# A change to a kernel

A Trainium2 kernel in Tile for eight cores. Each change is traced through the code before it is run; then its result is given, and at the end why.

## The inputs

From the reference program:

~~~python
kernel_name = 'mk_prb_d1_jaxref_r4_1b7da6'
~~~

The reference program's inputs, by name, type and shape, before any split over the cores:

~~~text
L0_attn_hidden_states: bfloat16 [1, 2048, 1024]
L0_attn_in_proj_w: bfloat16 [10304, 1024]
L0_attn_conv_weight: bfloat16 [6144, 4]
L0_attn_conv_bias: bfloat16 [6144]
L0_attn_dt_bias: bfloat16 [64]
L0_attn_A_log: bfloat16 [64]
L0_attn_D: bfloat16 [64]
L0_attn_norm_weight: bfloat16 [4096]
L0_attn_out_proj_w: bfloat16 [1024, 4096]
L0_ffn_W_base: bfloat16 [1024, 1024]
L0_ffn_b_base: bfloat16 [1024]
L0_ffn_W_router: bfloat16 [8, 1024]
L0_ffn_A: bfloat16 [8, 16, 1024]
L0_ffn_B: bfloat16 [8, 1024, 16]
~~~

## The kernel

This version passes the check below.

~~~python
import concourse.bass as bass
import concourse.tile as tile
from concourse import mybir
from concourse.masks import make_identity
BF = mybir.dt.bfloat16
F32 = mybir.dt.float32
ALU = mybir.AluOpType
ACT = mybir.ActivationFunctionType
ALL = ("core_a", "core_b", "hbm")
RG = [list(range(8))]
L = 2048
DM = 1024
W = 512
NW = L // W
T = W // 8
Q = 128
NQ = W // Q
KT = DM // 128
NT = 6
EPS = 1e-5
PIECES = [(0, 0, 4), (1, 0, 4), (2, 0, 4), (3, 0, 2), (3, 2, 1), (3, 3, 1)]
LOADS = {0: [4], 1: [5], 2: [6, 7], 3: [8], 5: [9], 6: [10, 11], 7: [12, 13], 9: [14], 10: [15]}
EARLY = {6: [10], 8: [12], 10: [15]}
DIFF_AT = {0: [4], 1: [5], 2: [6], 3: [7], 4: [8], 5: [9], 7: [11], 8: [13], 9: [14]}
EXP_AT = {0: [2], 1: [3, 4], 2: [5], 4: [6], 5: [7, 8], 6: [9, 10], 8: [11], 9: [12, 13], 10: [14, 15]}
NSEM = NW + 2 + 2 * len(PIECES)
EXPS, SILU = "natural_log_exp_and_others", "silu_and_others"
def input_shard_spec():
    return {
        "L0_attn_A_log": (ALL,),
        "L0_attn_D": (ALL,),
        "L0_attn_norm_weight": (ALL,),
        "L0_attn_out_proj_w": (None, ALL),
        "L0_ffn_W_base": (ALL, None),
        "L0_ffn_b_base": (ALL,),
        "L0_ffn_B": (None, ALL, None),
    }
def kernel(tc, ins, outs):
    nc = tc.nc
    V, S, P, PE, SP = nc.vector, nc.scalar, nc.gpsimd, nc.tensor, nc.sync
    hs = ins["L0_attn_hidden_states"]
    in_w = ins["L0_attn_in_proj_w"]
    cw, cb = ins["L0_attn_conv_weight"], ins["L0_attn_conv_bias"]
    out = outs[0]
    pid = SP.partition_id()
    from contextlib import ExitStack
    with ExitStack() as es:
        const = es.enter_context(tc.sbuf_pool(name="const", bufs=1))
        keep = es.enter_context(tc.sbuf_pool(name="keep", bufs=1))
        xn = [keep.tile([128, 8, KT, T], BF, name=f"xn{w}") for w in range(NW)]
        recv = [keep.tile([128, 8, NQ, 128], BF, name=f"recv{w}") for w in range(2)]
        g0 = keep.tile([128, 8, KT, T], BF, name="g0")
        hwt_all = keep.tile([128, 8, NW, T], BF, name="hwt_all")
        rdt = keep.tile([128, 8, 2, 8], F32, name="rdt")
        wo = keep.tile([128, 4, DM], BF, name="wo")
        wbt = keep.tile([128, KT + 1, 128], BF, name="wbt")
        resb = keep.tile([128, NW * NQ, 128], BF, name="resb")
        ps = es.enter_context(tc.psum_pool(name="ps", bufs=1))
        def bank(name, tag, dtype=F32, shape=None, bufs=1):
            return ps.tile(shape or [128, 512], dtype, name=name, tag=tag, bufs=bufs)
        ident = const.tile([128, 128], BF, name="ident")
        make_identity(nc, ident[:])
        identf = const.tile([128, 128], F32, name="identf")
        make_identity(nc, identf[:])
        one = const.tile([128, 1], BF, name="one")
        P.memset(one[:], 1.0)
        carry = const.tile([128, NT, 3], BF, name="carry")
        P.memset(carry[:], 0.0)
        onet = const.tile([128, 1], F32, name="onet")
        V.memset(onet[:], 1.0)
        mhalf = const.tile([128, 1], F32, name="mhalf")
        V.memset(mhalf[:], -0.5)
        ET = mybir.EngineType
        es.enter_context(tc.manual_schedule(engines={ET.Activation, ET.Pool, ET.SP}))
        wa = es.enter_context(tc.sbuf_pool(name="wa", bufs=2))
        cc = es.enter_context(tc.collective(
            replica_groups=RG, sems=NSEM,
            shared_outs=[t[:] for t in (*xn, *recv, g0, hwt_all, rdt)]))
        free_sems = list(cc.sems)
        def exchange(out, in_, **pattern):
            sem = free_sems.pop(0)
            inc = cc.remote_dma_broadcast_einops(out, in_, remote_sem=sem, **pattern)
            cc.wait_inc(sem, inc, acquire=[out])
        sstack = ExitStack()
        st = sstack.enter_context(tc.sbuf_pool(name="st", bufs=1))
        ident2 = st.tile([128, 2, 2, 128], F32, name="ident2")
        tri2 = st.tile([128, 2, 2, 128], F32, name="tri2")
        def build(t, sgns):
            P.memset(t[:], 0.0)
            for b in range(2):
                P.memset(t[64 * b:64 * b + 64, b], 1.0)
                for r in range(2):
                    blk = t[64 * b:64 * b + 64, b, r, :]
                    for sgn in sgns:
                        P.affine_select(out=blk, in_=blk, compare_op=ALU.is_ge, fill=0.0,
                                        base=-sgn * 64 * r, pattern=[[sgn, 128]], channel_multiplier=-sgn)
        build(tri2, (1,))
        xr = []
        for q in range(2):
            t = st.tile([128, DM], BF, name=f"xr{q}")
            SP.dma_start(out=t[:],
                         in_=hs[0].rearrange("(w r) c -> w r c", r=W)[2 * q:2 * q + 2, bass.ds(pid * T, T), :])
            xr.append(t)
        dtr_raw = st.tile([72, DM], BF, name="dtr_raw")
        S.dma_start(out=dtr_raw[0:64, :], in_=in_w[10240:10304, :])
        S.dma_start(out=dtr_raw[64:72, :], in_=ins["L0_ffn_W_router"][:, :])
        dtb = const.tile([128, 64], BF, name="dtb")
        S.dma_start(out=dtb[:], in_=ins["L0_attn_dt_bias"][:].partition_broadcast(128))
        alog = const.tile([128, 8], BF, name="alog")
        S.dma_start(out=alog[:], in_=ins["L0_attn_A_log"][:].partition_broadcast(128))
        a_raw = st.tile([128, DM], BF, name="a_raw")
        S.dma_start(out=a_raw[:], in_=ins["L0_ffn_A"][:, :, :].rearrange("e r d -> (e r) d"))
        raw = {}
        def load_rows(c, base):
            t = st.tile([128, DM], BF, name=f"raw{c}", tag="raw", bufs=6)
            SP.dma_start(out=t[:], in_=in_w[bass.ds(base, 128), :])
            raw[c] = t
        row_base = {c: pid * 512 + (4096 + c * 128) for c in range(4)}
        row_base[4] = pid * 128 + 8192
        row_base[5] = pid * 128 + 9216
        for c in range(4):
            row_base[6 + c] = pid * 512 + c * 128
        order = (4, 5, 0, 1, 2, 3)
        for c in order:
            load_rows(c, row_base[c])
        cwb = const.tile([128, NT, 4], BF, name="cwb")
        cbb = const.tile([128, NT], BF, name="cbb")
        SP.dma_start(out=cwb[:, 0:4, :], in_=cw[bass.ds(pid * 512, 512), :].rearrange("(a p) k -> p a k", p=128))
        SP.dma_start(out=cwb[:, 4, :], in_=cw[bass.ds(pid * 128 + 4096, 128), :])
        SP.dma_start(out=cwb[:, 5, :], in_=cw[bass.ds(pid * 128 + 5120, 128), :])
        SP.dma_start(out=cbb[:, 0:4], in_=cb[bass.ds(pid * 512, 512)].rearrange("(a p) -> p a", p=128))
        SP.dma_start(out=cbb[:, 4:5], in_=cb[bass.ds(pid * 128 + 4096, 128)].rearrange("(a p) -> p a", p=128))
        SP.dma_start(out=cbb[:, 5:6], in_=cb[bass.ds(pid * 128 + 5120, 128)].rearrange("(a p) -> p a", p=128))
        nwb = const.tile([128, 4], BF, name="nwb")
        SP.dma_start(out=nwb[:], in_=ins["L0_attn_norm_weight"][:].rearrange("(a p) -> p a", p=128))
        dsb = const.tile([128, 4], BF, name="dsb")
        for h in range(2):
            SP.dma_start(out=dsb[64 * h:64 * h + 64, :],
                         in_=ins["L0_attn_D"][:].rearrange("(j two) -> two j", two=2)[h, :].partition_broadcast(64))
        for c in (6, 7, 8, 9):
            load_rows(c, row_base[c])
        wo_raw = st.tile([128, KT, 512], BF, name="wo_raw")
        for h in range(2):
            SP.dma_start(out=wo_raw[:, 4 * h:4 * h + 4, :],
                         in_=ins["L0_attn_out_proj_w"][512 * h:512 * h + 512, :].rearrange("(a p) i -> p a i", p=128))
        wb_raw = st.tile([128, DM], BF, name="wb_raw", tag="raw", bufs=6)
        SP.dma_start(out=wb_raw[:], in_=ins["L0_ffn_W_base"][:, :])
        bm_raw = st.tile([128, 8, 16], BF, name="bm_raw")
        SP.dma_start(out=bm_raw[:], in_=ins["L0_ffn_B"][:, :, :].rearrange("e o r -> o e r"))
        bias = const.tile([128, 128], BF, name="bias")
        SP.dma_start(out=bias[:], in_=ins["L0_ffn_b_base"][:].partition_broadcast(128))
        startup = es.enter_context(ExitStack())
        startup.enter_context(tc.manual_schedule(engines={ET.PE, ET.DVE}))
        S.preload_act_table_set(EXPS)
        def evac(dst, src, on_act):
            if on_act:
                S.activation(dst, src, ACT.Copy)
            else:
                V.tensor_copy(out=dst, in_=src)
        def transpose_rows(src_of, n, name, tag):
            tp = bank(name, tag, BF, [128, KT, 128], bufs=2 if tag in ("acc", "out") else 1)
            for k in range(KT):
                PE.transpose(tp[:, k, :n], src_of(k), ident[:n, :n])
            return tp
        win = {}
        def make_win(c, tag, on_act):
            tp = transpose_rows(lambda k: raw[c][:, 128 * k:128 * k + 128], 128, "tpw", tag)
            win[c] = keep.tile([128, KT, 128], BF, name=f"win{c}")
            evac(win[c][:], tp[:], on_act)
        def norm_stats(q, halves):
            if 0 in halves:
                norm[q] = [st.tile([128, 2, 6], F32, name="stats", bufs=2)]
            stats = norm[q][0]
            for j in halves:
                V.bn_stats(stats[:, j, :], xr[q][:, 512 * j:512 * j + 512])
            if 1 in halves:
                mv = st.tile([128, 2], F32, name="mv", bufs=2)
                V.bn_aggr(mv[:], stats[:].rearrange("p a b -> p (a b)"))
                rs = st.tile([128, 1], F32, name="rs", bufs=2)
                V.tensor_scalar(out=rs[:], in0=mv[:, 1:2], scalar1=EPS, scalar2=None, op0=ALU.add)
                P.tensor_tensor(out=rs[:], in0=rs[:], in1=mhalf[:], op=ALU.pow)
                norm[q] += [mv, rs]
        def norm_apply(q, tag):
            _, mv, rs = norm[q]
            xq = xr[q]
            V.tensor_scalar(out=xq[:], in0=xq[:], scalar1=mv[:, 0:1], scalar2=rs[:], op0=ALU.subtract, op1=ALU.mult)
            tp = bank("tpx", tag, BF, [128, KT, 2, T])
            for k in range(KT):
                PE.transpose(tp[:, k, :, :].rearrange("p a b -> p (a b)"), xq[:, 128 * k:128 * k + 128], ident[:])
            return tp
        def norm_out(q, tp):
            m = mine[q] = st.tile([128, 2, KT, T], BF, name=f"mine{q}")
            V.tensor_copy(out=m[:, 0], in_=tp[:, :, 0, :])
            S.activation(m[:, 1], tp[:, :, 1, :], ACT.Copy)
        def gather_xn(w):
            exchange(xn[w][:], mine[w // 2][:, w % 2], repeat="R p k f -> S p R k f")
        def project_mine(q):
            hp = bank("hp", "out", F32, [128, 200], bufs=2)
            for k in range(KT):
                for j in range(2):
                    PE.matmul(hp[64 * j:64 * j + 64, :], mine[q][:, j, k, :], art[:, k, :],
                              start=(k == 0), stop=(k == KT - 1))
            return hp
        def step_sizes(q):
            z = st.tile([128, 64], F32, name="z", bufs=2)
            V.tensor_tensor(out=z[:], in0=hps[q][:, 128:192], in1=dtbf[:], op=ALU.add)
            e = st.tile([128, 64], F32, name="ze", bufs=2)
            V.tensor_scalar(out=e[:], in0=z[:], scalar1=-1.0, scalar2=None, op0=ALU.mult)
            V.tensor_tensor(out=e[:], in0=e[:], in1=z[:], op=ALU.min)
            S.activation(e[:], e[:], ACT.Exp)
            S.activation(e[:], e[:], ACT.Ln, bias=onet[:])
            return z, e
        def step_out(q, z, e):
            V.scalar_tensor_tensor(out=sdt[:, :, q, :], in0=z[:].rearrange("p (s h) -> p s h", s=8), scalar=0.0,
                                   in1=e[:].rearrange("p (s h) -> p s h", s=8), op0=ALU.max, op1=ALU.add)
        def router_exp(q):
            hp = hps[q]
            lg = st.tile([128, 8], F32, name="lg", bufs=2)
            V.tensor_copy(out=lg[:], in_=hp[:, 192:200])
            m8 = st.tile([128, 8], F32, name="m8", bufs=2)
            V.max(out=m8[:], in_=lg[:])
            nm = st.tile([128, 1], F32, name="nm", bufs=2)
            V.tensor_scalar(out=nm[:], in0=m8[:, 0:1], scalar1=-1.0, scalar2=None, op0=ALU.mult)
            ex = st.tile([128, 9], F32, name="ex", bufs=2)
            S.activation(ex[:, 0:8], lg[:], ACT.Exp, bias=nm[:])
            S.activation(ex[:, 8:9], m8[:, 1:2], ACT.Exp, bias=nm[:])
            return lg, m8, ex
        def router_weights(q, lg, m8, ex):
            den = st.tile([128, 1], F32, name="den", bufs=2)
            V.tensor_scalar(out=den[:], in0=ex[:, 8:9], scalar1=1.0, scalar2=0.5, op0=ALU.add, op1=ALU.mult)
            V.reciprocal(den[:], den[:])
            wt = st.tile([128, 8], F32, name="wt", bufs=2)
            V.scalar_tensor_tensor(out=wt[:], in0=lg[:], scalar=m8[:, 1:2], in1=ex[:, 0:8], op0=ALU.is_ge, op1=ALU.mult)
            V.tensor_scalar(out=wt[:], in0=wt[:], scalar1=den[:], scalar2=None, op0=ALU.mult)
            hw = st.tile([128, 8, 16], BF, name="hw", bufs=2)
            V.tensor_tensor(out=hw[:], in0=hps[q][:, 0:128].rearrange("p (e r) -> p e r", e=8),
                            in1=wt[:].unsqueeze(2).to_broadcast([128, 8, 16]), op=ALU.mult)
            return hw
        def router_out(q, hw):
            tp = bank("tph", "tr", BF, [128, 128])
            PE.transpose(tp[:], hw[:].rearrange("p e r -> p (e r)"), ident[:])
            V.tensor_copy(out=hwt[:, 2 * q:2 * q + 2, :].rearrange("p a b -> p (a b)"), in_=tp[:])
        def whole(src, mat, name):
            pt = bank(name, "misc", F32, [128, 2, NQ, 16])
            view = src[:].rearrange("p (j r) q h -> p r j (q h)", r=2)
            for b in range(2):
                for r in range(2):
                    PE.matmul(pt[:, b], mat[:, b, r, :], view[:, r], start=(r == 0), stop=(r == 1))
            return pt
        def heads(t, w, j):
            return t[:, w % 2, j, 8 * (w // 2):8 * (w // 2) + 8]
        art = st.tile([128, KT, 200], BF, name="art")
        sdt = st.tile([128, 8, 2, 8], F32, name="sdt")
        hwt = st.tile([128, NW, T], BF, name="hwt")
        da = const.tile([128, 8, 2, 8], F32, name="da")
        dtc = const.tile([128, 2, NQ, 16], F32, name="dtc")
        cum = const.tile([128, 2, NQ, 16], F32, name="cum")
        cts = st.tile([128, 128], F32, name="cts")
        dram = es.enter_context(tc.tile_pool(name="dram", bufs=1, space=bass.MemoryType.DRAM))
        dr = dram.tile([128, 128], F32, name="dr")
        norm, mine, hps = {}, {}, {}
        conv_out, gates = {}, {}
        cums, es_eb, es_E, es_end = {}, {}, {}, {}
        chunks = [(w, j) for w in range(NW) for j in range(NQ)]
        def proj(w, c):
            acc = bank("acc", "acc", bufs=2)
            for k in range(KT):
                PE.matmul(acc[:], win[c][:, k, :], xn[w][:, :, k, :], start=(k == 0), stop=(k == KT - 1))
            return acc
        def unit(w, c):
            conv(w, c, *conv_in(w, c, proj(w, c)))
        def conv_in(w, c, acc):
            if w not in conv_out:
                conv_out[w] = wa.tile([128, NT, W], BF, name="cv")
            h = wa.tile([128, 3 + W], BF, name="h")
            S.activation(h[:, 3:], acc[:], ACT.Copy)
            pr = wa.tile([128, 4, W], BF, name="pr")
            S.activation(pr[:, 3, :], acc[:], ACT.Identity, scale=cwf[:, c, 3:4])
            if w == 0:
                S.activation(pr[:, 2, 1:W], acc[:, 0:W - 1], ACT.Identity, scale=cwf[:, c, 2:3])
                P.memset(pr[:, 2, 0:1], 0.0)
                P.memset(h[:, 0:3], 0.0)
                P.tensor_copy(out=carry[:, c, :], in_=h[:, W:W + 3])
            return h, pr
        def conv(w, c, h, pr):
            if w:
                V.tensor_copy(out=h[:, 0:3], in_=carry[:, c, :])
                if w + 1 < NW:
                    V.tensor_copy(out=carry[:, c, :], in_=h[:, W:W + 3])
            for k in range(3 if w else 2):
                V.tensor_scalar(out=pr[:, k, :], in0=h[:, k:k + W], scalar1=cwf[:, c, k:k + 1], scalar2=None,
                                op0=ALU.mult)
            V.tensor_tensor(out=pr[:, 0:2, :], in0=pr[:, 0:2, :], in1=pr[:, 2:4, :], op=ALU.add)
            V.tensor_tensor(out=conv_out[w][:, c, :], in0=pr[:, 0, :], in1=pr[:, 1, :], op=ALU.add)
        def silu(w, c):
            t = conv_out[w]
            S.activation(t[:, c, :], t[:, c, :], ACT.Silu, bias=cbf[:, c:c + 1])
        def gate(w, c):
            if w not in gates:
                gates[w] = wa.tile([128, 4, W], BF, name="sg")
            acc = proj(w, 6 + c)
            S.activation(gates[w][:, c, :], acc[:], ACT.Silu)
        def decay_load(n):
            if n >= len(chunks):
                return
            w, j = chunks[n]
            row = (w % 2) * 64 + j * 16 + (w // 2) * 8
            cumb = wa.tile([128, 8, Q], F32, name="cumb", bufs=3)
            SP.dma_start(out=cumb[:], in_=dr[row:row + 8, :].partition_broadcast(128))
            cums[n] = [cumb, None]
        def decay_diff(n):
            if n >= len(chunks):
                return
            cumb = cums[n][0]
            cumd = cums[n][1] = wa.tile([128, 8, Q], F32, name="cumd", bufs=2)
            P.tensor_tensor(out=cumd[:], in0=cumb[:],
                            in1=heads(cum, *chunks[n]).unsqueeze(2).to_broadcast([128, 8, Q]), op=ALU.subtract)
            P.affine_select(out=cumd[:], in_=cumd[:], compare_op=ALU.is_ge, fill=-1.0e30, base=0,
                            pattern=[[0, 8], [1, Q]], channel_multiplier=-1)
        def decay_exp(n):
            if n >= len(chunks):
                return
            cumb, cumd = cums.pop(n)
            pool, bufs = (wa, 2) if n % 6 < 2 else (wb2, 4)
            eb = pool.tile([128, 8, Q], BF, name="eb", bufs=bufs)
            S.activation(eb[:], cumb[:], ACT.Exp)
            E = pool.tile([128, 8, Q], BF, name="E", bufs=bufs)
            S.activation(E[:], cumd[:], ACT.Exp)
            es_eb[chunks[n]], es_E[chunks[n]] = eb, E
        def residual(w):
            rw = resb[:, NQ * w:NQ * w + NQ, :]
            P.tensor_tensor(out=rw, in0=rw, in1=bias[:].unsqueeze(1).to_broadcast([128, NQ, 128]), op=ALU.add)
        def ffn(w):
            fp = bank("fp", "out", F32, [128, NQ, 128], bufs=2)
            for t in range(NQ):
                for k in range(KT + 1):
                    for r in range(2):
                        lhs = xn[w][:, 2 * t + r, k, :] if k < KT else hwt_all[:, 2 * t + r, w, :]
                        PE.matmul(fp[64 * r:64 * r + 64, t, :], lhs, wbt[:, k, :], start=(k == 0), stop=(k == KT))
            rw = resb[:, NQ * w:NQ * w + NQ, :]
            with tc.issue_after(state["ygi"].ins):
                V.tensor_tensor(out=rw, in0=fp[:], in1=rw, op=ALU.add)
        state, ready, sends = {}, {}, {}
        sent, done, stores = [], [], []
        piece_of = {(w, j): (n, w, j0, nj) for n, (w, j0, nj) in enumerate(PIECES) for j in range(j0, j0 + nj)}
        def prep(w, j):
            cv = conv_out[w]
            sl = slice(j * Q, j * Q + Q)
            eb, E = es_eb[w, j], es_E[w, j]
            dx = wb2.tile([128, 4, Q], BF, name="dx", bufs=3)
            ends = es_end[w, j] = wa.tile([128, 2, 8], BF, name="ends", bufs=6)
            V.tensor_copy(out=ends[:, 0, :], in_=eb[:, :, Q - 1])
            V.tensor_copy(out=ends[:, 1, :], in_=E[:, :, Q - 1])
            tp = bank("tps", "tr", BF, [128, 5, 128])
            for c in range(5):
                PE.transpose(tp[:, c, :], cv[:, c, sl], ident[:])
            xdt = wb2.tile([128, 8, 64], BF, name="xdt", bufs=3)
            V.tensor_tensor(out=xdt[:], in0=tp[:, 0:4, :].rearrange("p a (b c) -> p (a b) c", b=2),
                            in1=heads(dtc, w, j).unsqueeze(2).to_broadcast([128, 8, 64]), op=ALU.mult)
            bt = wb2.tile([128, 128], BF, name="bt", bufs=3)
            S.activation(bt[:], tp[:, 4, :], ACT.Copy)
            cbp = bank("cbp", "misc", F32, [128, 128])
            PE.matmul(cbp[:], cv[:, 4, sl], cv[:, 5, sl], start=True, stop=True)
            cbs = wb2.tile([128, 128], BF, name="cbs")
            S.activation(cbs[:], cbp[:], ACT.Copy)
            M = E
            V.tensor_tensor(out=M[:], in0=E[:], in1=cbs[:].unsqueeze(1).to_broadcast([128, 8, Q]), op=ALU.mult)
            first = (w == 0 and j == 0)
            last = (w == NW - 1 and j == NQ - 1)
            ce = xw = None
            if not first:
                ce = eb
                V.tensor_tensor(out=ce[:], in0=eb[:], in1=cv[:, 5, sl].unsqueeze(1).to_broadcast([128, 8, Q]),
                                op=ALU.mult)
            if not last:
                xw = wb2.tile([128, 8, 64], BF, name="xw", bufs=3)
                P.tensor_tensor(out=xw[:], in0=xdt[:], in1=es_end[w, j][:, 1, :].unsqueeze(2).to_broadcast([128, 8, 64]), op=ALU.mult)
            P.tensor_tensor(out=dx[:], in0=cv[:, 0:4, sl], in1=dsb[:].unsqueeze(2).to_broadcast([128, 4, Q]), op=ALU.mult)
            ready[w, j] = (eb, dx, xdt, bt, M, ce, xw)
        def main_y(w, j):
            eb, dx, xdt, bt, M, ce, xw = ready[w, j]
            first = ce is None
            yp = bank("yp", "Y", F32, [128, 4, Q])
            for p4 in range(4):
                for hh in range(2):
                    h = 2 * p4 + hh
                    PE.matmul(yp[64 * hh:64 * hh + 64, p4, :], xdt[:, h, :], M[:, h, :], start=True, stop=first)
                if not first:
                    for hh in range(2):
                        h = 2 * p4 + hh
                        PE.matmul(yp[64 * hh:64 * hh + 64, p4, :], state["bf"][:, h, :], ce[:, h, :],
                                  start=False, stop=True)
            y = wb2.tile([128, 4, Q], BF, name="y")
            V.tensor_tensor(out=y[:], in0=yp[:], in1=dx[:], op=ALU.add)
            yg = wb2.tile([128, 4, Q], BF, name="yg")
            state["ygi"] = V.tensor_tensor(out=yg[:], in0=y[:], in1=gates[w][:, :, j * Q:j * Q + Q], op=ALU.mult)
            state[w, j] = (y, yg)
        def main_s(w, j):
            eb, dx, xdt, bt, M, ce, xw = ready.pop((w, j))
            if xw is None:
                return
            sp = bank("sp", "S", F32, [128, 8, 64])
            PE.matmul(sp[:].rearrange("p a b -> p (a b)"), bt[:], xw[:].rearrange("p a b -> p (a b)"),
                      start=True, stop=True)
            sn = wb2.tile([128, 8, 64], F32, name="sn", bufs=1)
            if ce is None:
                V.tensor_copy(out=sn[:], in_=sp[:])
            else:
                V.tensor_tensor(out=sn[:], in0=state["dec"][:], in1=sp[:], op=ALU.add)
            sb = state["bf"] = wb2.tile([128, 8, 64], BF, name="sb")
            V.tensor_copy(out=sb[:], in_=sn[:])
            n = NQ * w + j + 1
            if n + 1 < len(chunks):
                dec = state["dec"] = wb2.tile([128, 8, 64], F32, name="dec", bufs=1)
                P.tensor_tensor(out=dec[:], in0=sn[:],
                                in1=es_end[chunks[n]][:, 0, :].unsqueeze(2).to_broadcast([128, 8, 64]), op=ALU.mult)
        def variance(w, j):
            y = state[w, j][0]
            ysq = wb2.tile([128, 4, Q], BF, name="ysq", bufs=1)
            S.activation(ysq[:], y[:], ACT.Square)
            vp = bank("vp", "misc", F32, [128, 1])
            for i in range(4):
                PE.matmul(vp[:], ysq[:, i, :], one[:], start=(i == 0), stop=(i == 3))
            rs = wb2.tile([128, 1], F32, name="rsd")
            V.tensor_scalar(out=rs[:], in0=vp[:], scalar1=1.0 / 512.0, scalar2=EPS, op0=ALU.mult, op1=ALU.add)
            P.tensor_tensor(out=rs[:], in0=rs[:], in1=mhalf[:], op=ALU.pow)
            state["rs", w, j] = rs
        def post(w, j):
            n, _, j0, nj = piece_of[w, j]
            y, yg = state.pop((w, j))
            rs = state.pop(("rs", w, j))
            if j == j0:
                sends[n] = wb2.tile([128, 8, nj, 128], BF, name="send", tag="send", bufs=1,
                                    padded_shape=[128, 8, NQ, 128])
            send = sends[n]
            for h in range(2):
                op = bank("op", "out", F32, [128, 4, 128], bufs=2)
                for i in range(4):
                    PE.matmul(op[:].rearrange("p a b -> p (a b)"), yg[:, i, :], wo[:, i, 512 * h:512 * h + 512],
                              start=(i == 0), stop=(i == 3))
                dst = send[:, 4 * h:4 * h + 4, j - j0, :]
                if h == 0:
                    V.tensor_scalar(out=dst, in0=op[:], scalar1=rs[:], scalar2=None, op0=ALU.mult)
                else:
                    S.activation(dst, op[:], ACT.Identity, scale=rs[:])
            if j == j0 + nj - 1:
                r = recv[w % 2][:, :, j0:j0 + nj, :]
                sent.append((r, send))
        def send_partials():
            if sent:
                r, send = sent.pop(0)
                exchange(r, send[:], rearrange="R p S t c -> S p R t c")
        def final(n):
            w, j0, nj = PIECES[n]
            rw = resb[:, NQ * w + j0:NQ * w + j0 + nj, :]
            rv = recv[w % 2][:, :, j0:j0 + nj, :]
            o = wb2.tile([128, nj, 128], BF, name="o", tag="o", bufs=1, padded_shape=[128, NQ, 128])
            if w + 1 < NW - 1:
                with tc.issue_after(state["ygi"].ins):
                    for m in (4, 2, 1):
                        V.tensor_tensor(out=rv[:, 0:m], in0=rv[:, 0:m], in1=rv[:, m:2 * m], op=ALU.add)
                    V.tensor_tensor(out=o[:], in0=rv[:, 0], in1=rw, op=ALU.add)
            else:
                fp = bank("fo", "out", F32, [128, nj, 128], bufs=2)
                for r in range(8):
                    PE.matmul(fp[:].rearrange("p a b -> p (a b)"), ident[:], rv[:, r].rearrange("p a b -> p (a b)"),
                              start=(r == 0), stop=(r == 7))
                V.tensor_tensor(out=o[:], in0=fp[:], in1=rw, op=ALU.add)
            buf = xn[w - 1] if w else g0
            g = buf[:].rearrange("p r k t -> p (r k t)")[:, 1024 * j0:1024 * (j0 + nj)].rearrange(
                "p (t r c) -> p t r c", r=8, t=nj)
            done.append((g, o, w, j0, nj))
        def send_output():
            if done:
                g, o, *where = done.pop(0)
                exchange(g, o[:], repeat="R p t c -> S p t R c")
                stores.append((g, *where))
        def store():
            if not stores:
                return
            g, w, j0, nj = stores.pop(0)
            t0 = w * W + j0 * 128
            SP.dma_start(out=out[0, t0:t0 + nj * 128, :].rearrange("(t p) c -> p t c", p=128),
                         in_=g.rearrange("p t r c -> p t (r c)"))
        def run_exps(n):
            for i in EXP_AT.get(n, ()):
                decay_exp(i)
        def run_diffs(n):
            for i in DIFF_AT.get(n, ()):
                decay_diff(i)
        av = const.tile([128, 8], F32, name="av")
        S.activation(av[:], alog[:], ACT.Exp)
        tp = transpose_rows(lambda k: dtr_raw[:, 128 * k:128 * k + 128], 72, "tpd", "Y")
        evac(art[:, :, 128:200], tp[:, :, 0:72], True)
        tp = transpose_rows(lambda k: a_raw[:, 128 * k:128 * k + 128], 128, "tpa", "S")
        evac(art[:, :, 0:128], tp[:], True)
        norm_stats(0, (0, 1))
        norm_stats(1, (0,))
        tp0 = norm_apply(0, "tr")
        norm_stats(1, (1,))
        make_win(4, "acc", True)
        norm_out(0, tp0)
        gather_xn(0)
        build(ident2, (1, -1))
        tp1 = norm_apply(1, "misc")
        dtbf = const.tile([128, 64], F32, name="dtbf")
        V.tensor_copy(out=dtbf[:], in_=dtb[:])
        make_win(5, "acc", False)
        norm_out(1, tp1)
        make_win(0, "Y", False)
        hps[0] = project_mine(0)
        hps[1] = project_mine(1)
        z0 = step_sizes(0)
        z1 = step_sizes(1)
        make_win(1, "S", True)
        step_out(0, *z0)
        step_out(1, *z1)
        exchange(rdt[:], sdt[:], rearrange="R p S q h -> S p R q h")
        gather_xn(1)
        acc4 = proj(0, 4)
        make_win(2, "Y", False)
        r0 = router_exp(0)
        r1 = router_exp(1)
        make_win(3, "S", False)
        cwf = const.tile([128, NT, 4], F32, name="cwf")
        V.tensor_copy(out=cwf[:], in_=cwb[:])
        cbf = const.tile([128, NT], F32, name="cbf")
        V.tensor_copy(out=cbf[:], in_=cbb[:])
        in4 = conv_in(0, 4, acc4)
        in5 = conv_in(0, 5, proj(0, 5))
        V.tensor_scalar(out=av[:], in0=av[:], scalar1=-1.0, scalar2=None, op0=ALU.mult)
        V.tensor_tensor(out=da[:], in0=rdt[:], in1=av[:].unsqueeze(1).unsqueeze(1).to_broadcast([128, 8, 2, 8]),
                        op=ALU.mult)
        pt = whole(da, tri2, "cp")
        V.tensor_copy(out=cum[:], in_=pt[:])
        hw0 = router_weights(0, *r0)
        ct = bank("ct", "misc", F32, [128, 128])
        PE.transpose(ct[:], cum[:].rearrange("p a b c -> p (a b c)"), identf[:])
        V.tensor_copy(out=cts[:], in_=ct[:])
        in0 = conv_in(0, 0, proj(0, 0))
        conv(0, 4, *in4)
        hw1 = router_weights(1, *r1)
        SP.dma_start(out=dr[:], in_=cts[:])
        decay_load(0)
        decay_load(1)
        conv(0, 5, *in5)
        in1 = conv_in(0, 1, proj(0, 1))
        decay_diff(0)
        router_out(0, hw0)
        router_out(1, hw1)
        exchange(hwt_all[:], hwt[:], repeat="R p w f -> S p R w f")
        conv(0, 0, *in0)
        in2 = conv_in(0, 2, proj(0, 2))
        decay_diff(1)
        pt = whole(rdt, ident2, "dtp")
        make_win(6, "Y", False)
        decay_exp(0)
        conv(0, 1, *in1)
        V.tensor_copy(out=dtc[:], in_=pt[:])
        in3 = conv_in(0, 3, proj(0, 3))
        conv(0, 2, *in2)
        decay_load(2)
        decay_exp(1)
        SP.dma_start(out=resb[:], in_=hs[0, :, bass.ds(pid * 128, 128)].rearrange("(a p) c -> p a c", p=128))
        make_win(7, "S", False)
        nw = const.tile([128, 4], F32, name="nw")
        V.tensor_copy(out=nw[:], in_=nwb[:])
        wot = {}
        def wo_rows(i):
            wot[i] = transpose_rows(lambda k: wo_raw[:, k, 128 * i:128 * i + 128], 128, "tpo", "out")
        def wo_out(i):
            V.tensor_scalar(out=wo[:, i, :], in0=wot.pop(i)[:].rearrange("p k a -> p (k a)"), scalar1=nw[:, i:i + 1],
                            scalar2=None, op0=ALU.mult)
        conv(0, 3, *in3)
        wo_rows(0)
        wo_rows(1)
        S.preload_act_table_set(SILU)
        make_win(8, "Y", False)
        silu(0, 4)
        silu(0, 5)
        silu(0, 0)
        silu(0, 1)
        make_win(9, "S", False)
        wo_out(0)
        wo_out(1)
        gate(0, 0)
        silu(0, 2)
        wo_rows(2)
        wo_out(2)
        wo_rows(3)
        wo_out(3)
        silu(0, 3)
        gate(0, 1)
        gather_xn(2)
        gather_xn(3)
        tp = transpose_rows(lambda k: wb_raw[:, 128 * k:128 * k + 128], 128, "tpb", "out")
        V.tensor_copy(out=wbt[:, 0:KT, :], in_=tp[:])
        tp = bank("tpm", "out", BF, [128, 128], bufs=2)
        PE.transpose(tp[:], bm_raw[:].rearrange("p e r -> p (e r)"), ident[:])
        V.tensor_copy(out=wbt[:, KT, :], in_=tp[:])
        sstack.close()
        wb2 = es.enter_context(tc.sbuf_pool(name="wb2", bufs=2, reuse_waits="tile"))
        decay_load(3)
        decay_diff(2)
        prep(0, 0)
        gate(0, 2)
        prep(0, 1)
        gate(0, 3)
        decay_diff(3)
        startup.close()
        for w in range(NW):
            more = w + 1 < NW
            for j in range(NQ):
                n = NQ * w + j
                for i in LOADS.get(n, ()):
                    decay_load(i)
                store()
                for i in EARLY.get(n, ()):
                    decay_diff(i)
                main_y(w, j)
                if n:
                    variance(*chunks[n - 1])
                if j == 0:
                    if more:
                        S.preload_act_table_set(EXPS)
                        run_exps(n)
                    if more:
                        unit(w + 1, 4)
                    main_s(w, 0)
                    if w:
                        post(w - 1, NQ - 1)
                    if more:
                        unit(w + 1, 5)
                    if w == 0 or not more:
                        ffn(w)
                    send_partials()
                    run_diffs(n)
                elif j == 1:
                    run_exps(n)
                    if more:
                        unit(w + 1, 0)
                    prep(w, 2)
                    main_s(w, 1)
                    post(w, 0)
                    if more:
                        unit(w + 1, 1)
                        residual(w)
                    else:
                        final(w - 1)
                        send_output()
                    run_diffs(n)
                elif j == 2:
                    if more:
                        unit(w + 1, 2)
                    prep(w, 3)
                    main_s(w, 2)
                    post(w, 1)
                    run_exps(n)
                    if more:
                        unit(w + 1, 3)
                    else:
                        send_partials()
                    if w + 2 < NW:
                        ffn(w + 1)
                    run_diffs(n)
                else:
                    S.preload_act_table_set(SILU)
                    if more:
                        silu(w + 1, 4)
                        silu(w + 1, 5)
                        gate(w + 1, 0)
                        silu(w + 1, 0)
                        silu(w + 1, 1)
                        gate(w + 1, 1)
                        silu(w + 1, 2)
                        silu(w + 1, 3)
                    post(w, 2)
                    if w == NW - 2:
                        residual(w + 1)
                    run_diffs(n)
                    if more:
                        gate(w + 1, 2)
                        prep(w + 1, 0)
                        gate(w + 1, 3)
                    main_s(w, 3)
                    if more:
                        prep(w + 1, 1)
                        if w:
                            final(w - 1)
                            send_output()
        variance(NW - 1, NQ - 1)
        send_partials()
        post(NW - 1, NQ - 1)
        final(3)
        send_partials()
        send_output()
        store()
        for n in (4, 5):
            final(n)
            send_output()
            store()
~~~

## The check

Each version is built for the chip and then run in the instruction-level simulator with its race detector on. The run must end, and the outputs must be finite and agree with the reference within bounds. A version can fail by a data race, a semaphore race, a deadlock, NaN or inf, wrong values, a read of memory that it has not written, or a refusal by the build. The simulator fills memory that was never written with NaN and refuses most reads of bytes that still belong to an earlier tile. Tile gives a tile its slot at its first write; tiles of one tag take their slots in the order in which the code first writes them, while other ready work may be reordered; a deadlock over slots is found when the kernel is built. The race detector takes semaphore waits and drains, with what follows from them, as order. Queue order serves between TensorE's matmuls and transposes, except in the row-tile case below; on another engine it does not order a compute instruction's write after an earlier compute instruction's read, whatever the distance. It also counts as data races, when nothing orders them, two engines on one PSUM bank and 32-partition quadrant, reads included; two matmuls from different row tiles of one tiling mode into one bank and quadrant; and two Pool instructions in which different Q7 cores both read or both write the same 16 partitions, the cores being counted from each operand's start partition. A wait on an engine's compute instruction covers its earlier compute instructions. Most reads of SBUF or PSUM bytes last written under another tensor's name are refused, padding included.

## Change 1, to the kernel above

~~~diff
--- before.py
+++ after.py
@@ -392,6 +392,11 @@
                                   start=False, stop=True)
             y = wb2.tile([128, 4, Q], BF, name="y")
             V.tensor_tensor(out=y[:], in0=yp[:], in1=dx[:], op=ALU.add)
+            state[w, j] = (y, None)
+            if w + 1 < NW or j:
+                gated(w, j)
+        def gated(w, j):
+            y = state[w, j][0]
             yg = wb2.tile([128, 4, Q], BF, name="yg")
             state["ygi"] = V.tensor_tensor(out=yg[:], in0=y[:], in1=gates[w][:, :, j * Q:j * Q + Q], op=ALU.mult)
             state[w, j] = (y, yg)
@@ -430,8 +435,11 @@
             y, yg = state.pop((w, j))
             rs = state.pop(("rs", w, j))
             if j == j0:
-                sends[n] = wb2.tile([128, 8, nj, 128], BF, name="send", tag="send", bufs=1,
-                                    padded_shape=[128, 8, NQ, 128])
+                if w + 1 < NW:
+                    sends[n] = wb2.tile([128, 8, nj, 128], BF, name="send", tag="send", bufs=1)[:]
+                else:
+                    sends[n] = g0[:].rearrange("p r k t -> p (r k t)")[:, 1024 * j0:1024 * (j0 + nj)].rearrange(
+                        "p (s t c) -> p s t c", s=8, t=nj)
             send = sends[n]
             for h in range(2):
                 op = bank("op", "out", F32, [128, 4, 128], bufs=2)
@@ -449,12 +457,12 @@
         def send_partials():
             if sent:
                 r, send = sent.pop(0)
-                exchange(r, send[:], rearrange="R p S t c -> S p R t c")
+                exchange(r, send, rearrange="R p S t c -> S p R t c")
         def final(n):
             w, j0, nj = PIECES[n]
             rw = resb[:, NQ * w + j0:NQ * w + j0 + nj, :]
             rv = recv[w % 2][:, :, j0:j0 + nj, :]
-            o = wb2.tile([128, nj, 128], BF, name="o", tag="o", bufs=1, padded_shape=[128, NQ, 128])
+            o = wb2.tile([128, nj, 128], BF, name="o", tag="o", bufs=2, padded_shape=[128, NQ, 128])
             if w + 1 < NW - 1:
                 with tc.issue_after(state["ygi"].ins):
                     for m in (4, 2, 1):
@@ -608,8 +616,7 @@
         gate(0, 3)
         decay_diff(3)
         startup.close()
-        for w in range(NW):
-            more = w + 1 < NW
+        for w in range(NW - 1):
             for j in range(NQ):
                 n = NQ * w + j
                 for i in LOADS.get(n, ()):
@@ -621,81 +628,103 @@
                 if n:
                     variance(*chunks[n - 1])
                 if j == 0:
-                    if more:
-                        S.preload_act_table_set(EXPS)
-                        run_exps(n)
-                    if more:
-                        unit(w + 1, 4)
+                    S.preload_act_table_set(EXPS)
+                    run_exps(n)
+                    unit(w + 1, 4)
                     main_s(w, 0)
                     if w:
                         post(w - 1, NQ - 1)
-                    if more:
-                        unit(w + 1, 5)
-                    if w == 0 or not more:
+                    unit(w + 1, 5)
+                    if w == 0:
                         ffn(w)
+                    run_diffs(n)
                     send_partials()
-                    run_diffs(n)
                 elif j == 1:
                     run_exps(n)
-                    if more:
-                        unit(w + 1, 0)
+                    unit(w + 1, 0)
                     prep(w, 2)
                     main_s(w, 1)
                     post(w, 0)
-                    if more:
-                        unit(w + 1, 1)
-                        residual(w)
-                    else:
-                        final(w - 1)
-                        send_output()
+                    unit(w + 1, 1)
+                    residual(w)
                     run_diffs(n)
                 elif j == 2:
-                    if more:
-                        unit(w + 1, 2)
+                    unit(w + 1, 2)
                     prep(w, 3)
                     main_s(w, 2)
                     post(w, 1)
                     run_exps(n)
-                    if more:
-                        unit(w + 1, 3)
-                    else:
-                        send_partials()
+                    unit(w + 1, 3)
                     if w + 2 < NW:
                         ffn(w + 1)
                     run_diffs(n)
                 else:
                     S.preload_act_table_set(SILU)
-                    if more:
-                        silu(w + 1, 4)
-                        silu(w + 1, 5)
+                    if w == NW - 2:
+                        for c in (4, 5, 0, 1, 2, 3):
+                            silu(w + 1, c)
+                        post(w, 2)
+                        residual(w + 1)
+                        prep(w + 1, 0)
+                        main_s(w, 3)
                         gate(w + 1, 0)
-                        silu(w + 1, 0)
-                        silu(w + 1, 1)
+                        prep(w + 1, 1)
                         gate(w + 1, 1)
-                        silu(w + 1, 2)
-                        silu(w + 1, 3)
+                        final(w - 1)
+                        send_output()
+                        continue
+                    silu(w + 1, 4)
+                    silu(w + 1, 5)
+                    gate(w + 1, 0)
+                    silu(w + 1, 0)
+                    silu(w + 1, 1)
+                    gate(w + 1, 1)
+                    silu(w + 1, 2)
+                    silu(w + 1, 3)
                     post(w, 2)
-                    if w == NW - 2:
-                        residual(w + 1)
                     run_diffs(n)
-                    if more:
-                        gate(w + 1, 2)
-                        prep(w + 1, 0)
-                        gate(w + 1, 3)
+                    gate(w + 1, 2)
+                    prep(w + 1, 0)
+                    gate(w + 1, 3)
                     main_s(w, 3)
-                    if more:
-                        prep(w + 1, 1)
-                        if w:
-                            final(w - 1)
-                            send_output()
-        variance(NW - 1, NQ - 1)
+                    prep(w + 1, 1)
+                    if w:
+                        final(w - 1)
+                        send_output()
+        w = NW - 1
+        store()
+        main_y(w, 0)
+        variance(w - 1, NQ - 1)
+        gate(w, 2)
+        main_s(w, 0)
+        gate(w, 3)
+        gated(w, 0)
+        prep(w, 2)
+        post(w - 1, NQ - 1)
         send_partials()
-        post(NW - 1, NQ - 1)
-        final(3)
+        store()
+        main_y(w, 1)
+        variance(w, 0)
+        main_s(w, 1)
+        prep(w, 3)
+        post(w, 0)
+        main_y(w, 2)
+        variance(w, 1)
+        main_s(w, 2)
+        post(w, 1)
         send_partials()
+        main_y(w, 3)
+        variance(w, 2)
+        variance(w, 3)
+        post(w, 2)
+        send_partials()
+        final(2)
         send_output()
+        post(w, 3)
+        send_partials()
+        ffn(w)
         store()
-        for n in (4, 5):
+        for n in (3, 4, 5):
             final(n)
             send_output()
             store()
~~~

### Trace

**Step 1. Hunks in order.**
- `main_y` splits: `yg` and `state["ygi"]` move into `gated`, called at once except for chunk (3,0).
- `post`: for window 3 the send buffer becomes a view of `g0`; windows 0 to 2 keep tag "send", now without `padded_shape`.
- `send_partials` passes `send` instead of `send[:]`.
- `final`: tag "o" goes from `bufs=1` to `bufs=2`.
- The loop runs w = 0..2, `send_partials` follows `run_diffs`, and w = 2, j = 3 gets its own branch ending in `continue`.
- Window 3 is written out: `gate(3,2)`, `gate(3,3)`, `ffn(3)` and `final(2)` move later.

**Step 2. Are semaphores and pieces still matched?** `NSEM` = 4+2+12 = 18. Exchanges used: `gather_xn` four times, `rdt`, `hwt_all`, then partials and outputs.
Partials: piece 0 goes at (1,0) and piece 1 at (2,0). In the tail, piece 2 goes after `post(w - 1, NQ - 1)`, piece 3 after `post(w, 1)`, piece 4 after `post(w, 2)` and piece 5 after `post(w, 3)`. That is six.
Outputs: `final(0)` at (1,3), `final(1)` before `continue`, `final(2)`, then 3, 4, 5. Six again, so `free_sems.pop(0)` runs 18 times, each semaphore used once.
Stores: output 0 is popped at (2,0), output 1 by the first `store()` of the tail; the second finds an empty list; output 2 is popped after `ffn(w)`, and three more follow in the last loop. All six rows reach `out`.

**Step 3. Is `g0` free when `post(3, 0)` writes it?** `final(0)` sends peers' results into `g0`: `buf = xn[w - 1] if w else g0`. The receiver does `cc.wait_inc(sem, inc, acquire=[out])`, then the SP store at (2,0) reads all 4096 elements. `post(3,0)` writes in window 3, under the same tensor name, so Tile orders that write behind the store's DMA completion, which itself follows all peers' increments. No later exchange targets `g0`: outputs 1 to 5 go to xn[0], xn[1] and xn[2]. Nothing remote can land there any more.

Ranges: piece 3 takes 0:2048 as [8,2,128], piece 4 takes 2048:3072, piece 5 takes 3072:4096. Each is filled by both halves `4*h` for each of its j before it is pushed to `sent`, so every sent byte is written first. The pieces are disjoint, so no send source is overwritten. VectorE and ScalarE write bf16 in SBUF, which is legal.

**Step 4. Can a remote write into `recv` meet a reader?** Piece 2 enters recv[0], read by peers' `final(0)`. Output 0 has come from every peer, hence after its `final(0)`, and its exchange precedes piece 2's. Piece 3 enters recv[1], read by `final(1)`; output 1's exchange and wait precede piece 3's in the code. Moving output 2 behind pieces 3 and 4 adds no conflict, since `final(2)` reads recv[0], which no later piece overwrites. Which engine runs the waits is not printed; the exchange order relevant to recv reuse is that of the passing version.

Could output 2 overwrite xn[1] on a slow peer? It needs piece 2 from all peers, sent after their ffn(1), gates and projections of window 1. Output 3 writes xn[2], whose readers end with `ffn(2)` and `gate(2, ...)`. The late `ffn(3)` reads xn[3], never a target again.

**Step 5. Is each value produced before its reader?** `main_s(2,3)` reads `es_end[(3,0)]`; `prep(w + 1, 0)` is above it. `main_s(3,0)` reads (3,1), prepared before the loop ends. `main_s(3,1)` reads (3,2); `prep(w, 2)` came earlier. `main_s(3,2)` has n = 15 and skips `dec`. The dropped `main_s(3,3)` would have returned at `if xw is None`.
`gated(3,0)` reads four gates: gate(3,0) and gate(3,1) in the loop, 2 and 3 just above it. `post(3,0)` follows it, so `yg` is not None. `variance(3,0)` needs only `y`.
Decay tables: the largest keys are LOADS 10, EARLY 10, DIFF_AT 9, EXP_AT 10, all below n = 11, so the `continue` loses none. The Silu set, loaded at (2,3), stays; no Exp comes afterwards.

**Step 6. Do slots cycle?** `yg` has 2: at `gated(3,0)` yg(2,2) was released by `post(w, 2)`, and yg(2,3) is live. yg(3,1) needs yg(2,3), consumed by `post(2,3)` above `main_y(3,1)`; yg(3,2) follows post(3,0), yg(3,3) follows post(3,1).
`y` has 2: y(3,1) follows variance(2,3), y(3,2) follows gated(3,0) and variance(3,0), y(3,3) follows variance(3,1).
`rsd` has 2: the back-to-back variance(3,2) and (3,3) take slots whose readers, post(3,0) and post(3,1), are earlier.
`dx`, `xdt`, `bt`, `xw` have 3: at prep(3,1) chunks (2,3), (3,0), (3,1) are held at most; prep(3,2) follows main_s(2,3), prep(3,3) follows main_s(3,0).
Tag "out" has 2 banks: op, op of post(3,2), then `fo` of final(2), then op, op of post(3,3). The last waits for `fo` to be evacuated, which waits on piece 2 from peers; their piece 2 was sent before that point and needs nothing later. Tag "misc" serves `vp` and `cbp`, each read soon after by DVE or ACT.

**Step 7. Can the fixed queues block each other?** Pool order in the tail: pow for (2,3), dec(3,0), xw and dx of (3,2), piece 2's trigger, then pow(3,0), dec(3,1). Each input is made by earlier work: sn(3,0) needs xw(3,0), made in the loop. ACT runs Square, gate 2, gate 3, prep copies, then post(2,3); gate inputs need only xn[3] and `win`. Even were the exchange waits blocking in program order, every core sends piece k before waiting on it. No cycle appears.

**Step 8. Space.** Only "o" grows, by 1024 bytes. keep: 97,024. const, padded to 32 bytes: about 3,488. wa: 12,288+2,112+8,192+8,192+12,288+8,192+8,192+192 = 59,648. wb2: eb and E 16,384, dx and xdt 6,144, bt 768, cbs 512, xw 3,072, y and yg 4,096, sn, sb, dec 6,144, ysq 1,024, rsd 64, send 8,192, o 2,048 = 48,448. The sum is 208,608. The Trainium skill's SBUF page leaves 224 − 16, about 208 KiB, or about 212,800 bytes, so about 4,200 remain. It fits, unless the collective reserves SBUF out of sight.

**Step 9. Residual and scheduling edges.** `residual(3)` is at (2,3), before `ffn(3)`; `ffn(3)` precedes `final(3)`, which reads resb. `state["ygi"]` is yg(3,3) when `ffn(3)` uses it and yg(2,3) for `final(1)`; neither depends on the instruction held behind it. `final(2)` reads resb[8:12], completed by ffn(2) and residual(2).

**Step 10. Weighing.** No fault was met. The riskiest new access is the local write of `g0` by `post(3,0)` after remote writes; the store at (2,0), behind `acquire=[out]`, closes it. Residual doubt lies in unseen collective rules and the space margin. The forecast is a pass.

Verdict before the run: it passes the check (chance of passing: 83 in 100).

### Result

The version failed with a data race.

~~~text
concourse.bass_interp.WorkerRaceCondition: Worker process crashed during simulation: 1 (exit code 1), 2 (exit code 1), 3 (exit code 1), 4 (exit code 1), 5 (exit code 1), 6 (exit code 1), 7 (exit code 1), 8 (exit code 1)
Worker 1 raised bass_rust.RaceCondition: Multi-core race on recv1_107: prior op issued by core 0, current op issued by core 3 (detected on core 0)
WRITE(recv1_107) without proper synchronization with prior op READ(recv1_107) which is core 0 DVE instruction #346, but this WRITE is only synchronized with core 0 DVE instructions through #295.
Prior Instruction I-2576 : DVE TensorTensor wait:S[DVE_88]>=342 out=[dt.bfloat16@recv1_107_set:[[4096, 128], [1, 1024]]] in=[dt.bfloat16@recv1_107_set:[[4096, 128], [1, 1024]], dt.bfloat16@recv1_107_set+1024:[[4096, 128], [1, 1024]]] op=AluOpType.add  update:S[DVE_88]++1 layer=timed_kernel
Current Instruction I-2799 :  PL RemoteDMABroadcastHostgenTriggerAnt wait:S[Activation_88]>=201 out=[dt.bfloat16@recv1_107_set:[[4096, 128], [512, 8], [1, 256]]] in=[dt.bfloat16@g0_108_set:[[4096, 128], [1, 2048]]] contiguous_bytes=512 remote_sem=112 remote_sem_name=collective_11_88 local_sem_update=SyncUpdate(sync_type='semaphore', id=119, ant_name='DMAHOSTGEN0_88', update_mode='sem-add-imm', update_value=16, update_reg=None) src_stride_d=512 src_stride_i=262144 src_stride_j=0 dst_stride_s=1024 dst_stride_i=262144 dst_stride_j=0 dim_i=128 dim_j=1 dst_shared=False cce=0 cce_dtype=0 replica_gro [cut]
Prior Instruction Traceback:
File "kernel.py", line 673, in kernel
final(w - 1)
File "kernel.py", line 469, in final
V.tensor_tensor(out=rv[:, 0:m], in0=rv[:, 0:m], in1=rv[:, m:2 * m], op=ALU.add)
Current Instruction Traceback:
File "kernel.py", line 715, in kernel_kern
~~~

## Trying a fix

Core 3's piece 3 (source `g0`, 2048 elements, 512-byte runs) is pushed into core 0's recv[1] while core 0's `final(1)`, in its `m` = 2 add (DVE #346), may still read it; the push is ordered only after DVE #295. By default `cc.wait_inc` holds no engine, so step 4's wait of output 1 orders users of xn[0], not piece 3's push. Before the change, output 2's trigger stood ahead of piece 3 on Pool: it needed `final(2)`, hence every peer's piece 2, sent behind that peer's output 1. The later `final(2)` and `send_output()` drop that chain. The send view in `g0` brings order after output 0 only. Each of pieces 3, 4 and 5 must follow output 1 from all peers. Building them in xn[0], output 1's acquired buffer, supplies this and leaves output 2 late.

~~~diff
--- before.py
+++ after.py
@@ -439,5 +439,5 @@
                     sends[n] = wb2.tile([128, 8, nj, 128], BF, name="send", tag="send", bufs=1)[:]
                 else:
-                    sends[n] = g0[:].rearrange("p r k t -> p (r k t)")[:, 1024 * j0:1024 * (j0 + nj)].rearrange(
+                    sends[n] = xn[0][:].rearrange("p r k t -> p (r k t)")[:, 1024 * j0:1024 * (j0 + nj)].rearrange(
                         "p (s t c) -> p s t c", s=8, t=nj)
             send = sends[n]
~~~

DVE and ACT write xn[0] only after output 1's count and its SP store; each peer raised that count after its `final(1)`, and the piece triggers wait for those writes. xn[0] has g0's 4096 elements, its window 0 readers are finished, and no later output targets it, so space is unchanged. `post(3, 0)` may now stall on output 1, but that needs only piece 1 from the peers, so no cycle arises. A second ordering fault hidden behind this one is the main risk. Chance of passing: 86 in 100.

The patched version passed the check.

The run confirms that the patched version passes the simulator's check; it was not run on a chip. The patch cures the fault, since the triggers of pieces 3, 4 and 5 now wait for writes that follow output 1 from every peer. It gives up `g0` as send buffer, and `post(3, 0)` now waits for output 1's arrival and store. Putting `final(2)` and its `send_output()` before piece 3's `send_partials()` would restore the earlier chain.

## Why change 1 failed

A remote write into `recv[w % 2]` may start only when the sender depends on something that each receiver sent after its last read there. By default `cc.wait_inc` delays later accesses to its `acquire=` buffers, not a later send that depends on none of them. Before the change, `final(2)` reading piece 2 supplied that dependence.

On a chip (not run) a core lagging in `final(1)` would have its `recv[1]` overwritten, since the printed code orders nothing there; timing may hide it.

The trace in hindsight. Step 4 asked the right question and closed it falsely: "output 1's exchange and wait precede piece 3's in the code". It assumed that a wait written earlier holds the later send.

The same step said that the order "relevant to recv reuse is that of the passing version" and that moving output 2 "adds no conflict". The passing kernel ran `final(w - 1)` and `send_output()` at w = 3, j = 1, and piece 3's `send_partials()` at j = 2, so that order had changed.

Step 4's argument for piece 2 has the same flaw, though its conclusion holds: each peer's Pool sends piece 1 after output 0, the core's own `final(1)` reads piece 1, and output 1 leaves before piece 2. Step 3 rightly found the local write of `g0` safe, but Step 10 ranked it above the real risk: that buffer ties piece 3 to output 0, while the patched version's xn[0] ties it to output 1. Step 8's total of 208,608 bytes recounts correctly, and the patched version leaves it unchanged.

To carry over. When a change moves a reduction past a later push into a reused receive buffer, find the data read or buffer acquired on the sender that proves every peer has finished reading; by default an earlier `wait_inc` serves accesses to its `acquire=` buffers, not a push that depends on none of them.
